# A change to a kernel

A Trainium2 kernel in Tile for eight cores. Each change is traced through the code before it is run; then its result is given, and at the end why.

## The inputs

From the reference program:

~~~python
kernel_name = 'mk_seq_postln_d1_jaxref_r8_0adee2'
~~~

The reference program's inputs, by name, type and shape, before any split over the cores:

~~~text
L0_attn_x: bfloat16 [4, 1024, 128]
L0_attn_Wq: bfloat16 [128, 128]
L0_attn_Wk: bfloat16 [128, 128]
L0_attn_Wv: bfloat16 [128, 128]
L0_attn_Wo: bfloat16 [128, 128]
L0_attn_Wg1: bfloat16 [128, 8]
L0_attn_Wg2: bfloat16 [8, 128]
L0_attn_ln_w: bfloat16 [128]
L0_attn_ln_b: bfloat16 [128]
L0_ffn_gate_w: bfloat16 [128, 8]
L0_ffn_Wg: bfloat16 [8, 128, 352]
L0_ffn_Wu: bfloat16 [8, 128, 352]
L0_ffn_Wd: bfloat16 [8, 352, 128]
L0_ffn_Sg: bfloat16 [128, 176]
L0_ffn_Su: bfloat16 [128, 176]
L0_ffn_Sd: bfloat16 [176, 128]
~~~

## The kernel

This version passes the check below.

~~~python
import numpy as np
import ml_dtypes
import concourse.bass as bass
import concourse.tile as tile
from concourse import mybir
from concourse.libnrt import (
    PhysicalAddress,
    get_dma_mask_from_physical,
    logical_to_physical_core_id,
)
BF = mybir.dt.bfloat16
FH = mybir.dt.float16
F32 = mybir.dt.float32
U32 = mybir.dt.uint32
ACT = mybir.ActivationFunctionType
ALU = mybir.AluOpType
EPS = 1e-5
NE = 8
NI = 352
NG = 2
TG = 256
NCH = 2
SC = 64.0
def input_shard_spec():
    return {"L0_attn_x": (("core_a", "core_b"), None, None)}
def _rope_tables():
    d = 8
    inv = 1.0 / 10000.0 ** (np.arange(0, d, 2, dtype=np.float32) / np.float32(d))
    pos = np.arange(1024, dtype=np.float32)
    ang = (pos[:, None] * inv[None, :].astype(np.float32)).astype(np.float32)
    cos = np.concatenate([np.cos(ang), np.cos(ang)], axis=-1)
    sin = np.concatenate([-np.sin(ang), np.sin(ang)], axis=-1)
    t = np.stack([cos, sin], axis=0).reshape(2, 2, 4, 128, 8) / 8.0
    own = t.transpose(1, 3, 0, 2, 4)
    pre = np.stack([np.zeros_like(own[0]), own[0]])
    t = np.stack([pre, own], axis=2).reshape(256, 128)
    return np.ascontiguousarray(t).astype(np.float16)
def _consts():
    ident = np.eye(128, dtype=np.float32)
    m = np.arange(128) % 64
    causal = (np.arange(64)[None, :] >= m[:, None]).astype(np.float32)
    p = np.arange(128)
    bd = (p[:, None] // 8 == p[None, :] // 8).astype(np.float32)
    cen = ident - 1.0 / 128
    return np.concatenate([ident, causal, bd, cen], axis=1).astype(np.float16)
def _identb():
    return np.eye(128, dtype=np.float32).astype(ml_dtypes.bfloat16)
def _consts32():
    p = np.arange(128)
    maskj = (((p[:, None] % 32) // 8) == np.arange(4)[None, :]).astype(np.float32)
    half = np.stack([(p < 64) * 0.5, (p >= 64) * 0.5], axis=1).astype(np.float32)
    iota8 = np.tile(np.arange(8, dtype=np.float32)[None, :], (128, 1))
    return np.concatenate([maskj, half, iota8], axis=1).astype(np.float32)
def kernel(tc, ins, outs):
    nc = tc.nc
    out = outs[0]
    x = ins["L0_attn_x"]
    Wq, Wk, Wv, Wo = (ins["L0_attn_" + n] for n in ("Wq", "Wk", "Wv", "Wo"))
    Wg1, Wg2 = ins["L0_attn_Wg1"], ins["L0_attn_Wg2"]
    ln_w, ln_b = ins["L0_attn_ln_w"], ins["L0_attn_ln_b"]
    gate_w = ins["L0_ffn_gate_w"]
    Wg, Wu, Wd = ins["L0_ffn_Wg"], ins["L0_ffn_Wu"], ins["L0_ffn_Wd"]
    Sg, Su, Sd = ins["L0_ffn_Sg"], ins["L0_ffn_Su"], ins["L0_ffn_Sd"]
    rope_d = nc.inline_tensor(_rope_tables(), name="rope_tab")
    const_d = nc.inline_tensor(_consts(), name="const_tab")
    identb_d = nc.inline_tensor(_identb(), name="identb_tab")
    const32_d = nc.inline_tensor(_consts32(), name="const32_tab")
    with (
        tc.sbuf_pool(name="w", bufs=1) as wp,
        tc.sbuf_pool(name="a", bufs=2) as ap,
        tc.sbuf_pool(name="h", bufs=4) as hp,
        tc.psum_pool(name="ps", bufs=7) as ps,
        tc.psum_pool(name="pd", bufs=1) as pd,
    ):
        x_all = wp.tile([128, 2, 4, 128], BF, name="x_all")
        rope = wp.tile([128, 2, 2, 4, 8], FH, name="rope")
        cst = wp.tile([128, 448], FH, name="cst")
        identb = wp.tile([128, 128], BF, name="identb")
        cst32 = wp.tile([128, 14], F32, name="cst32")
        wall = wp.tile([128, 384], BF, name="wall")
        w12 = wp.tile([128, 128], FH, name="w12")
        wo_sb = wp.tile([128, 128], BF, name="wo_sb")
        wg1_sb = wp.tile([128, 8], BF, name="wg1_sb")
        wg2_sb = wp.tile([8, 128], BF, name="wg2_sb")
        lnw_sb = wp.tile([128, 1], BF, name="lnw_sb")
        lnb_sb = wp.tile([128, 1], BF, name="lnb_sb")
        gw_sb = wp.tile([128, 8], BF, name="gw_sb")
        wg_sb = wp.tile([128, 24 * 128], BF, name="wg_sb")
        wu_sb = wp.tile([128, 24 * 128], BF, name="wu_sb")
        wd_sb = wp.tile([128, 24, 128], BF, name="wd_sb")
        recv = [wp.tile([128, 8, NCH * 128], BF, name=f"recv{g}") for g in range(NG)]
        warm = wp.tile([128, 1], F32, name="warm")
        nc.vector.memset(warm[:], 0.0)
        nc.sync.dma_start(
            out=x_all[:], in_=x[0].rearrange("(h p c) e -> p h c e", h=2, c=4)
        )
        nc.scalar.dma_start(out=identb[:], in_=identb_d[:, :])
        nc.scalar.activation(warm[:], warm[:], ACT.Silu)
        nc.gpsimd.dma_start(out=wall[:, 0:128], in_=Wq[:, :])
        nc.sync.dma_start(out=wall[:, 128:256], in_=Wk[:, :])
        ppe = nc.tensor.partition_id()
        hpe = ppe % 2
        pid = nc.sync.partition_id()
        nc.scalar.dma_start(out=wall[:, 256:384], in_=Wv[:, :])
        nc.sync.dma_start(
            out=rope[:].rearrange("p a b c e -> p (a b c e)"),
            in_=rope_d[bass.ds((pid % 2) * 128, 128), :],
        )
        nc.gpsimd.dma_start(out=cst[:], in_=const_d[:, :])
        nc.gpsimd.dma_start(out=cst32[:], in_=const32_d[:, :])
        nc.gpsimd.dma_start(out=wg1_sb[:], in_=Wg1[:, :])
        nc.gpsimd.dma_start(out=wg2_sb[:], in_=Wg2[:, :])
        nc.sync.dma_start(out=wo_sb[:], in_=Wo[:, :])
        nc.sync.dma_start(out=lnw_sb[:], in_=ln_w[:].rearrange("(p o) -> p o", o=1))
        nc.sync.dma_start(out=lnb_sb[:], in_=ln_b[:].rearrange("(p o) -> p o", o=1))
        nc.sync.dma_start(out=gw_sb[:], in_=gate_w[:, :])
        nc.vector.memset(wg_sb[:, 176:256], 0.0)
        nc.vector.memset(wu_sb[:, 176:256], 0.0)
        nc.vector.memset(wd_sb[:, 1, :], 0.0)
        nc.sync.dma_start(out=wg_sb[:, 0:176], in_=Sg[:, :])
        nc.sync.dma_start(out=wu_sb[:, 0:176], in_=Su[:, :])
        nc.sync.dma_start(out=wd_sb[:, 0, :], in_=Sd[0:128, :])
        nc.sync.dma_start(out=wd_sb[0:48, 1, :], in_=Sd[128:176, :])
        wdf = Wd[:, :, :].rearrange("e i h -> (e i) h")
        for hlf in range(2):
            es = slice(4 * hlf, 4 * hlf + 4)
            cs = slice(256 + 1408 * hlf, 256 + 1408 * hlf + 1408)
            nc.sync.dma_start(
                out=wg_sb[:, cs].rearrange("p (e i) -> p e i", e=4),
                in_=Wg[es, :, :].rearrange("e p i -> p e i"),
            )
            nc.sync.dma_start(
                out=wu_sb[:, cs].rearrange("p (e i) -> p e i", e=4),
                in_=Wu[es, :, :].rearrange("e p i -> p e i"),
            )
            nc.sync.dma_start(
                out=wd_sb[:, 2 + 11 * hlf : 13 + 11 * hlf, :],
                in_=wdf[1408 * hlf : 1408 * hlf + 1408, :].rearrange("(k p) h -> p k h", p=128),
            )
        ident = cst[:, 0:128]
        causal = cst[:, 128:192]
        bdm = cst[:, 192:320]
        cen = cst[:, 320:448]
        maskj = cst32[:, 0:4]
        half5 = cst32[:, 4:6]
        iota8 = cst32[:, 6:14]
        nhalf = wp.tile([128, 4], F32, name="nhalf")
        nc.gpsimd.memset(nhalf[:], -0.5)
        r1 = [wp.tile([128, NCH, 132], F32, name=f"r1{g}") for g in range(NG)]
        for g in range(NG):
            nc.gpsimd.memset(r1[g][:, :, 128:129], float(np.sqrt(128 * EPS)))
        lnw32 = wp.tile([128, 1], F32, name="lnw32")
        w1f = wp.tile([128, 128], F32, name="w1f")
        cen32 = wp.tile([128, 128], F32, name="cen32")
        nc.gpsimd.tensor_copy(lnw32[:], lnw_sb[:])
        nc.gpsimd.tensor_scalar(
            out=w1f[:], in0=wo_sb[:], scalar1=lnw32[:, 0:1], scalar2=None, op0=ALU.mult
        )
        nc.gpsimd.tensor_copy(cen32[:], cen)
        xflat = x_all[:].rearrange("p h c e -> p (h c e)")
        xT = wp.tile([128, 512], BF, name="xT")
        xpT = wp.tile([128, 512], BF, name="xpT")
        x_ps = ps.tile([128, 4, 128], BF, name="x_ps", tag="mm")
        for c in range(4):
            nc.tensor.transpose(x_ps[:, c, :], xflat[:, bass.ds(hpe * 512 + c * 128, 128)], identb[:])
        for g in range(NG):
            eng = nc.scalar.copy if g else nc.vector.tensor_copy
            eng(
                xT[:, g * TG : (g + 1) * TG].rearrange("e (p c) -> e p c", c=4),
                x_ps[:, :, g * 64 : (g + 1) * 64].rearrange("e c p -> e p c"),
            )
        xp_ps = ps.tile([128, 4, 128], BF, name="xp_ps", tag="mm")
        for c in range(4):
            nc.tensor.transpose(xp_ps[:, c, :], x_all[:, 0, c, :], identb[:])
        nc.vector.tensor_copy(
            xpT[:].rearrange("e (p c) -> e p c", c=4), xp_ps[:].rearrange("e c p -> e p c")
        )
        qk = [wp.tile([128, NCH, 2, 128], FH, name=f"qk{g}") for g in range(NG)]
        v2 = [wp.tile([128, NCH, 2, 128], FH, name=f"v2{g}") for g in range(NG)]
        gt = [wp.tile([128, NCH, 128], FH, name=f"gt{g}") for g in range(NG)]
        qkr = [wp.tile([128, NCH, 2, 128], FH, name=f"qkr{g}") for g in range(NG)]
        def proj(g):
            for c in range(NCH):
                pj = ps.tile([128, 384], F32, name=f"pj{g}{c}", tag="mm")
                o = (g * NCH + c) * 128
                nc.tensor.matmul(pj[:], lhsT=xT[:, o : o + 128], rhs=wall[:], start=True, stop=True)
                nc.scalar.activation(
                    qk[g][:, c].rearrange("p a e -> p (a e)"), pj[:, 0:256], ACT.Silu
                )
                pjs[g].append(pj)
                if g == 1:
                    for c2 in range(2):
                        nc.scalar.activation(
                            v2[g][:, c, c2, :], pj[:, 256:384], ACT.Copy, scale=half5[:, c2 : c2 + 1]
                        )
        pjs = [[], []]
        def v2_dve(g):
            for c in range(NCH):
                nc.vector.tensor_tensor(
                    out=v2[g][:, c],
                    in0=pjs[g][c][:, 256:384].unsqueeze(1).broadcast_to([128, 2, 128]),
                    in1=half5.unsqueeze(2).broadcast_to([128, 2, 128]),
                    op=ALU.mult,
                )
        def rope_apply(dst, src, which, cs, rep, nm):
            nch = cs.stop - cs.start
            cosb = rope[:, which, 0, cs, :].unsqueeze(2).broadcast_to([128, nch, rep, 8])
            sinv = rope[:, which, 1, cs, :]
            ta = wp.tile([128, nch, rep, 8], FH, name="ta" + nm)
            tb = wp.tile([128, nch, rep, 8], FH, name="tb" + nm)
            s3 = src.rearrange("p c (h d) -> p c h d", d=8)
            nc.vector.tensor_tensor(out=ta[:], in0=s3, in1=cosb, op=ALU.mult)
            for hh in range(2):
                nc.vector.tensor_tensor(
                    out=tb[:, :, :, 4 * hh : 4 * hh + 4],
                    in0=s3[:, :, :, 4 - 4 * hh : 8 - 4 * hh],
                    in1=sinv[:, :, 4 * hh : 4 * hh + 4].unsqueeze(2).broadcast_to([128, nch, rep, 4]),
                    op=ALU.mult,
                )
            nc.vector.tensor_tensor(
                out=dst.rearrange("p c (h d) -> p c h d", d=8), in0=ta[:], in1=tb[:], op=ALU.add
            )
        kp = wp.tile([128, 4, 128], FH, name="kp")
        vp = wp.tile([128, 4, 128], FH, name="vp")
        kpr = wp.tile([128, 4, 128], FH, name="kpr")
        def prefix_proj():
            for hf in range(2):
                pp = ps.tile([128, 2, 256], F32, name=f"pp{hf}", tag="mm")
                cs = slice(2 * hf, 2 * hf + 2)
                for c in range(2):
                    o = (2 * hf + c) * 128
                    nc.tensor.matmul(
                        pp[:, c, :], lhsT=xpT[:, o : o + 128], rhs=wall[:, 128:384], start=True, stop=True
                    )
                nc.scalar.activation(kp[:, cs, :], pp[:, :, 0:128], ACT.Silu)
                nc.scalar.activation(vp[:, cs, :], pp[:, :, 128:256], ACT.Copy, scale=0.5)
        aT = wp.tile([128, 128], F32, name="aT")
        w2 = wp.tile([128, 128], FH, name="w2")
        xb = wp.tile([128, 4, 128], F32, name="xb")
        bcol = wp.tile([128, 128], FH, name="bcol")
        def prep_w12():
            w1t_ps = ps.tile([8, 128], BF, name="w1t_ps", tag="mm")
            nc.tensor.transpose(w1t_ps[:], wg1_sb[:], identb[:])
            w1t = wp.tile([8, 128], BF, name="w1t")
            nc.scalar.copy(w1t[:], w1t_ps[:])
            w12_ps = ps.tile([128, 128], F32, name="w12_ps", tag="mm")
            nc.tensor.matmul(w12_ps[:], lhsT=w1t[:], rhs=wg2_sb[:], start=True, stop=True)
            nc.scalar.copy(w12[:], w12_ps[:])
        def gates(g):
            g_ps = ps.tile([128, NCH, 128], F32, name=f"g_ps{g}", tag="mm")
            for c in range(NCH):
                o = (g * NCH + c) * 128
                nc.tensor.matmul(
                    g_ps[:, c, :], lhsT=xT[:, o : o + 128], rhs=w12[:], start=True, stop=True
                )
            nc.scalar.activation(gt[g][:], g_ps[:], ACT.Tanh, scale=0.5)
        def prep_wo():
            aT_ps = ps.tile([128, 128], F32, name="aT_ps", tag="mm")
            nc.tensor.matmul(aT_ps[:], lhsT=w1f[:], rhs=cen32[:], start=True, stop=True)
            nc.scalar.copy(aT[:], aT_ps[:])
            b_ps = ps.tile([128, 1], F32, name="b_ps", tag="mm")
            nc.tensor.matmul(b_ps[:], lhsT=wo_sb[:], rhs=lnb_sb[:], start=True, stop=True)
            nc.scalar.copy(bcol[:], b_ps[:, 0:1].broadcast_to([128, 128]))
        def prep_wo2():
            w2_ps = ps.tile([128, 128], F32, name="w2_ps", tag="mm")
            nc.tensor.matmul(w2_ps[:], lhsT=aT[:], rhs=cen32[:], start=True, stop=True)
            nc.scalar.activation(w2[:], w2_ps[:], ACT.Copy, scale=SC)
            xb_ps = ps.tile([128, 4, 128], F32, name="xb_ps", tag="mm")
            for c in range(4):
                nc.tensor.matmul(
                    xb_ps[:, c, :], lhsT=xT[:, c * 128 : (c + 1) * 128], rhs=cen,
                    start=(c == 0), stop=False,
                )
                nc.tensor.matmul(
                    xb_ps[:, c, :], lhsT=bcol[:], rhs=cen, start=False, stop=(c == 3)
                )
            nc.scalar.copy(xb[:], xb_ps[:])
        x2T = [wp.tile([128, TG], FH, name=f"x2T{g}") for g in range(NG)]
        cw = [wp.tile([128, NCH, 8], FH, name=f"cw{g}") for g in range(NG)]
        xc = [wp.tile([128, 8, TG], FH, name=f"xc{g}") for g in range(NG)]
        def attn_a(g):
            rope_apply(
                qkr[g][:].rearrange("p c a e -> p c (a e)"),
                qk[g][:].rearrange("p c a e -> p c (a e)"),
                1,
                slice(2 * g, 2 * g + 2),
                32,
                f"o{g}",
            )
            yield
            t_ps = ps.tile([128, 2, NCH, 128], FH, name=f"t_ps{g}", tag="mm")
            qkT = ap.tile([128, 2, TG], FH, name=f"qkT{g}", tag="qkT")
            qbd = ap.tile([128, 4, TG], FH, name=f"qbd{g}", tag="qbd")
            for a in range(2):
                for c in range(NCH):
                    nc.tensor.transpose(t_ps[:, a, c, :], qkr[g][:, c, a, :], ident)
            for a in range(2):
                nc.scalar.copy(qkT[:, a, :], t_ps[:, a].rearrange("p c n -> p (c n)"))
            yield
            for j in range(4):
                nc.vector.tensor_scalar(
                    out=qbd[:, j, :], in0=qkT[:, 0, :], scalar1=maskj[:, j : j + 1], scalar2=None, op0=ALU.mult
                )
            yield
            em = ap.tile([128, 4, NCH, 4, 64], FH, name=f"em{g}", tag="em")
            def energy(r):
                rows = slice(32 * r, 32 * r + 32)
                e_ps = ps.tile([128, NCH, 4, 64], F32, name=f"e_ps{g}{r}", tag="mm")
                for c in range(NCH):
                    for c2 in range(2):
                        o = c * 128 + c2 * 64
                        nc.tensor.matmul(
                            e_ps[64 * c2 : 64 * c2 + 64, c, :, :],
                            lhsT=qkT[rows, 1, o : o + 64],
                            rhs=qbd[rows, :, o : o + 64],
                            start=True,
                            stop=True,
                        )
                cb = causal.unsqueeze(1).broadcast_to([128, 8, 64])
                src = e_ps[:].rearrange("p c j n -> p (c j) n")
                eng = nc.vector
                if r == 0 or (g == 1 and r == 1):
                    et = ap.tile([128, 8, 64], FH, name=f"et{g}{r}", tag="et")
                    nc.scalar.copy(et[:], src)
                    src = et[:]
                    if r == 0:
                        eng = nc.gpsimd
                eng.tensor_tensor(
                    out=em[:, r].rearrange("p c j n -> p (c j) n"), in0=src, in1=cb, op=ALU.mult
                )
            for r in range(4):
                energy(r)
                yield
            s_ps = ps.tile([128, 4, 32], F32, name=f"s_ps{g}", tag="mm")
            terms = [(kpr[:, c], vp[:, c], 4) for c in range(4)]
            for gg in range(g):
                terms += [(qkr[gg][:, c, 1], v2[gg][:, c, c2], 4) for c in range(NCH) for c2 in range(2)]
            terms += [(qkr[g][:, i // 2, 1], v2[g][:, i // 2, i % 2], 3 - i) for i in range(3)]
            for i, (kk, vv, n) in enumerate(terms):
                for r in range(4):
                    rows = slice(32 * r, 32 * r + 32)
                    nc.tensor.matmul(
                        s_ps[rows, 4 - n :, :],
                        lhsT=kk[:, rows],
                        rhs=vv[:, rows].unsqueeze(1).broadcast_to([128, n, 32]),
                        start=(i == 0),
                        stop=(i == len(terms) - 1),
                    )
            s_sb = ap.tile([128, 4, 32], FH, name=f"s_sb{g}", tag="s_sb")
            nc.scalar.copy(s_sb[:], s_ps[:])
            yield
            s_bd = ap.tile([128, 4, 4, 32], FH, name=f"s_bd{g}", tag="s_bd")
            nc.vector.tensor_tensor(
                out=s_bd[:],
                in0=s_sb[:].unsqueeze(2).broadcast_to([128, 4, 4, 32]),
                in1=bdm.rearrange("p (r e) -> p r e", r=4).unsqueeze(1).broadcast_to([128, 4, 4, 32]),
                op=ALU.mult,
            )
            yield
            og = ap.tile([128, NCH, 128], FH, name=f"og{g}", tag="og")
            o_ps = ps.tile([128, NCH, 128], F32, name=f"o_ps{g}", tag="mm")
            for c in range(NCH):
                for c2 in range(2):
                    o = c * 128 + c2 * 64
                    nc.tensor.matmul(
                        o_ps[64 * c2 : 64 * c2 + 64, c, :],
                        lhsT=qkT[:, 0, o : o + 64],
                        rhs=s_bd[:, 2 * c + c2].rearrange("p r e -> p (r e)"),
                        start=(c == 0),
                        stop=False,
                    )
            hs = [4 * r + j for r in ((1, 2, 3, 0) if g == 0 else (2, 3, 0, 1)) for j in range(4)]
            for h in hs:
                for c in range(NCH):
                    for c2 in range(2):
                        nc.tensor.matmul(
                            o_ps[64 * c2 : 64 * c2 + 64, c, 8 * h : 8 * h + 8],
                            lhsT=em[:, h // 4, c, h % 4, :],
                            rhs=v2[g][:, c, c2, 8 * h : 8 * h + 8],
                            start=False,
                            stop=(h == hs[-1] and c == NCH - 1),
                        )
            yield
            nc.vector.scalar_tensor_tensor(
                out=og[:], in0=gt[g][:], scalar=1.0, in1=o_ps[:], op0=ALU.add, op1=ALU.mult
            )
            ogT_ps = ps.tile([128, NCH, 128], FH, name=f"ogT_ps{g}", tag="mm")
            for c in range(NCH):
                nc.tensor.transpose(ogT_ps[:, c, :], og[:, c, :], ident)
            ogT = ap.tile([128, TG], FH, name=f"ogT{g}", tag="ogT")
            nc.scalar.copy(ogT[:], ogT_ps[:].rearrange("p c n -> p (c n)"))
            rs1 = ln_rs(lambda c: og[:, c, :], f"a{g}", SC * SC)[1]
            yield
            y_ps = ps.tile([128, NCH, 128], F32, name=f"y_ps{g}", tag="mm")
            for c in range(NCH):
                nc.tensor.matmul(
                    y_ps[:, c, :], lhsT=ogT[:, c * 128 : (c + 1) * 128], rhs=w2[:], start=True, stop=True
                )
            yield
            ss = ap.tile([128, NCH], F32, name=f"ss{g}", tag="ss")
            sq = ap.tile([128, NCH, 132], BF, name=f"sq{g}", tag="sq")
            rs2 = ap.tile([128, NCH], F32, name=f"rs2{g}", tag="rs2")
            for c in range(NCH):
                nc.vector.scalar_tensor_tensor(
                    out=r1[g][:, c, 0:128],
                    in0=y_ps[:, c, :],
                    scalar=rs1[:, c : c + 1],
                    in1=xb[:, g * NCH + c, :],
                    op0=ALU.mult,
                    op1=ALU.add,
                )
                nc.scalar.activation(
                    sq[:, c, 0:129], r1[g][:, c, 0:129], ACT.Square,
                    scale=float(1.0 / np.sqrt(128.0)), accum_out=ss[:, c : c + 1],
                )
            nc.gpsimd.tensor_tensor(out=rs2[:], in0=ss[:], in1=nhalf[:, 0:NCH], op=ALU.pow)
            yield
            x2 = ap.tile([128, NCH, 128], FH, name=f"x2{g}", tag="x2")
            x2T_ps = ps.tile([128, NCH, 128], FH, name=f"x2T_ps{g}", tag="mm")
            for c in range(NCH):
                nc.scalar.activation(x2[:, c, :], r1[g][:, c, 0:128], ACT.Copy, scale=rs2[:, c : c + 1])
                nc.tensor.transpose(x2T_ps[:, c, :], x2[:, c, :], ident)
            nc.scalar.copy(
                x2T[g][:].rearrange("f (ch p) -> f ch p", ch=2),
                x2T_ps[:].rearrange("f c (n ch) -> f ch (c n)", ch=2),
            )
            l_ps = ps.tile([128, NCH, 8], F32, name=f"l_ps{g}", tag="mm")
            for c in range(NCH):
                nc.tensor.matmul(
                    l_ps[:, c, :], lhsT=x2T[g][:, c * 128 : (c + 1) * 128], rhs=gw_sb[:], start=True, stop=True
                )
            attn_state[g] = l_ps
        attn_state = {}
        def attn_b(g, xoff):
            l_ps = attn_state[g]
            lg = ap.tile([128, NCH, 8], F32, name=f"lg{g}", tag="lg")
            nc.vector.tensor_copy(lg[:], l_ps[:])
            mx = ap.tile([128, NCH, 8], F32, name=f"mx{g}", tag="mx")
            ix = ap.tile([128, NCH, 8], U32, name=f"ix{g}", tag="ix")
            for c in range(NCH):
                nc.vector.max(out=mx[:, c, :], in_=lg[:, c, :])
            dl = ap.tile([128, NCH], F32, name=f"dl{g}", tag="dl")
            nc.gpsimd.tensor_tensor(out=dl[:], in0=mx[:, :, 0], in1=mx[:, :, 1], op=ALU.subtract)
            th = ap.tile([128, NCH], F32, name=f"th{g}", tag="th")
            nc.scalar.activation(th[:], dl[:], ACT.Tanh, scale=0.5)
            pr = ap.tile([128, NCH, 2], F32, name=f"pr{g}", tag="pr")
            nc.gpsimd.tensor_scalar(out=pr[:, :, 0], in0=th[:], scalar1=0.5, scalar2=0.5, op0=ALU.mult, op1=ALU.add)
            nc.gpsimd.tensor_scalar(out=pr[:, :, 1], in0=th[:], scalar1=-0.5, scalar2=0.5, op0=ALU.mult, op1=ALU.add)
            for c in range(NCH):
                nc.vector.max_index(out=ix[:, c, :], in_max=mx[:, c, :], in_values=lg[:, c, :])
            ixf = ap.tile([128, NCH, 2], F32, name=f"ixf{g}", tag="ixf")
            nc.vector.tensor_copy(ixf[:], ix[:, :, 0:2])
            eq = ap.tile([128, NCH, 2, 8], F32, name=f"eq{g}", tag="eq")
            nc.vector.tensor_tensor(
                out=eq[:],
                in0=ixf[:].unsqueeze(3).broadcast_to([128, NCH, 2, 8]),
                in1=iota8.unsqueeze(1).unsqueeze(1).broadcast_to([128, NCH, 2, 8]),
                op=ALU.is_equal,
            )
            nc.vector.tensor_tensor(
                out=eq[:], in0=eq[:], in1=pr[:].unsqueeze(3).broadcast_to([128, NCH, 2, 8]), op=ALU.mult
            )
            nc.vector.tensor_tensor(out=cw[g][:], in0=eq[:, :, 0, :], in1=eq[:, :, 1, :], op=ALU.add)
            yield
            for ep in range(4):
                cb_ps = ps.tile([128, 2, TG], F32, name=f"cb{g}{ep}", tag="mm")
                for k in range(2):
                    for c in range(NCH):
                        nc.tensor.matmul(
                            cb_ps[:, k, c * 128 : (c + 1) * 128],
                            lhsT=cw[g][:, c, 2 * ep + k : 2 * ep + k + 1].broadcast_to([128, 128]),
                            rhs=ident,
                            start=True,
                            stop=True,
                        )
                src, eng = cb_ps[:], nc.vector
                if ep in xoff:
                    cbs = ap.tile([128, 2, TG], FH, name=f"cbs{g}{ep}", tag="cbs")
                    nc.scalar.copy(cbs[:], cb_ps[:])
                    src, eng = cbs[:], nc.gpsimd
                eng.tensor_tensor(
                    out=xc[g][:, 2 * ep : 2 * ep + 2, :],
                    in0=src,
                    in1=x2T[g][:].unsqueeze(1).broadcast_to([128, 2, TG]),
                    op=ALU.mult,
                )
                yield
        def ln_rs(src, nm, vscale):
            st = ap.tile([128, NCH, 6], F32, name="st" + nm, tag="st")
            mv = ap.tile([128, NCH, 2], F32, name="mv" + nm, tag="mv")
            rs = ap.tile([128, NCH], F32, name="rs" + nm, tag="rs")
            for c in range(NCH):
                nc.vector.bn_stats(st[:, c, :], src(c))
            for c in range(NCH):
                nc.vector.bn_aggr(mv[:, c, :], st[:, c, :])
            ve = ap.tile([128, NCH], F32, name="ve" + nm, tag="ve")
            nc.vector.tensor_scalar(
                out=ve[:], in0=mv[:, :, 1], scalar1=float(vscale), scalar2=EPS, op0=ALU.mult, op1=ALU.add
            )
            nc.gpsimd.tensor_tensor(out=rs[:], in0=ve[:], in1=nhalf[:, 0:NCH], op=ALU.pow)
            return mv, rs
        res = [wp.tile([128, NCH, 128], BF, name=f"res{g}") for g in range(NG)]
        def moe(g, off):
            d_ps = None
            pend = []
            def down():
                nonlocal d_ps
                i0, ht = pend.pop(0)
                if i0 == 0:
                    d_ps = pd.tile([128, NCH, 128], F32, name=f"d{g}", tag="d")
                    for c in range(NCH):
                        nc.tensor.matmul(
                            d_ps[:, c, :], lhsT=x2T[g][:, c * 128 : (c + 1) * 128], rhs=ident,
                            start=(c == 0), stop=False,
                        )
                for k in range(2):
                    for c in range(NCH):
                        nc.tensor.matmul(
                            d_ps[:, c, :],
                            lhsT=ht[:, k, c * 128 : (c + 1) * 128],
                            rhs=wd_sb[:, i0 + k, :],
                            start=False,
                            stop=(i0 + k == 23 and c == NCH - 1),
                        )
            for pi in range(12):
                gp = ps.tile([128, 2, TG], F32, name=f"gp{g}{pi}", tag="mm")
                up = ps.tile([128, 2, TG], F32, name=f"up{g}{pi}", tag="mm")
                for k in range(2):
                    i = 2 * pi + k
                    nc.tensor.matmul(
                        gp[:, k, :], lhsT=wg_sb[:, i * 128 : (i + 1) * 128], rhs=x2T[g][:], start=True, stop=True
                    )
                for k in range(2):
                    i = 2 * pi + k
                    wu_i = wu_sb[:, i * 128 : (i + 1) * 128]
                    if i < 2:
                        nc.tensor.matmul(up[:, k, :], lhsT=wu_i, rhs=x2T[g][:], start=True, stop=True)
                        continue
                    e0 = (i - 2) * 128 // NI
                    e1 = ((i - 1) * 128 - 1) // NI
                    nc.tensor.matmul(up[:, k, :], lhsT=wu_i, rhs=xc[g][:, e1, :], start=True, stop=True)
                    if e0 != e1:
                        b = e1 * NI - (i - 2) * 128
                        nc.tensor.matmul(
                            up[0:b, k, :], lhsT=wu_i[:, 0:b], rhs=xc[g][:, e0, :], start=True, stop=True
                        )
                sg = hp.tile([128, 2, TG], BF, name=f"sg{g}{pi}", tag=f"sg{g}")
                nc.scalar.activation(sg[:], gp[:], ACT.Silu)
                ht = hp.tile([128, 2, TG], BF, name=f"ht{g}{pi}", tag=f"ht{g}")
                if pi in off:
                    us = hp.tile([128, 2, TG], BF, name=f"us{g}{pi}", tag="us")
                    nc.scalar.copy(us[:], up[:])
                    nc.gpsimd.tensor_tensor(out=ht[:], in0=us[:], in1=sg[:], op=ALU.mult)
                else:
                    nc.vector.tensor_tensor(out=ht[:], in0=up[:], in1=sg[:], op=ALU.mult)
                pend.append((2 * pi, ht))
                if len(pend) > 2:
                    down()
                yield
            while pend:
                down()
            mv3, rs3 = ln_rs(lambda c: d_ps[:, c, :], f"c{g}", 1.0)
            for c in range(NCH):
                nc.vector.tensor_scalar(
                    out=res[g][:, c, :], in0=d_ps[:, c, :], scalar1=mv3[:, c, 0:1], scalar2=rs3[:, c : c + 1],
                    op0=ALU.subtract, op1=ALU.mult,
                )
        out_f = out[:, :, :].rearrange("b n e -> (b n) e")
        o4 = out_f.rearrange("(r g p c) e -> g p r (c e)", r=8, g=NG, c=NCH)
        def send(cc, g):
            nc.sync.dma_start(out=o4[g][:, 0, :], in_=res[g][:].rearrange("p c e -> p (c e)"))
            for arm in tc.SwitchCoreId([mybir.EngineType.Pool], n=128):
                rank = arm.logical % 8
                base = logical_to_physical_core_id(arm.logical - rank)
                tgt = PhysicalAddress.from_phys(base)
                if rank:
                    cc.remote_dma(
                        recv[g][:, rank, :],
                        res[g][:].rearrange("p c e -> p (c e)"),
                        remote_sem=cc.sems[g],
                        pid=tgt.pnc,
                        routing_id=tgt.rid,
                        dma_engine_mask=get_dma_mask_from_physical(arm.pa.phys, base),
                    )
                else:
                    if g == 0:
                        cc.wait_entry_barrier(synchronizes=[recv[0][:]])
                    tot = 0
                    for r in range(1, 8):
                        src = logical_to_physical_core_id(arm.logical + r)
                        tot += get_dma_mask_from_physical(src, base).bit_count()
                    cc.wait_inc(cc.sems[g], tot, acquire=[recv[g][:]])
            nc.sync.dma_start(out=o4[g][:, 1:8, :], in_=recv[g][:, 1:8, :])
        def drain(gen):
            for _ in gen:
                pass
        def step(gen, n=1):
            for _ in range(n):
                if next(gen, "end") == "end":
                    return False
            return True
        a0, a1 = attn_a(0), attn_a(1)
        b0, b1 = attn_b(0, (2, 3)), attn_b(1, (1, 2, 3))
        proj(0)
        prefix_proj()
        step(a0)
        step(a0)
        rope_apply(kpr[:], kp[:], 0, slice(0, 4), 16, "p")
        step(a0)
        v2_dve(0)
        prep_w12()
        step(a0)
        step(a0)
        step(a0)
        step(a0)
        step(a0)
        gates(0)
        step(a0)
        step(a0)
        prep_wo()
        prep_wo2()
        drain(a0)
        step(b0)
        proj(1)
        drain(b0)
        gates(1)
        drain(a1)
        drain(b1)
        for g in range(NG):
            nc.gpsimd.memset(recv[g][:], 0.0)
        with tc.collective(
            replica_groups=[list(range(8))], shared_outs=[r[:] for r in recv], sems=NG
        ) as cc:
            m0, m1 = moe(0, ()), moe(1, ())
            drain(m0)
            send(cc, 0)
            drain(m1)
            send(cc, 1)
~~~

## The check

Each version is built for the chip and then run in the instruction-level simulator with its race detector on. The run must end, and the outputs must be finite and agree with the reference within bounds. A version can fail by a data race, a semaphore race, a deadlock, NaN or inf, wrong values, a read of memory that it has not written, or a refusal by the build. The simulator fills memory that was never written with NaN and refuses most reads of bytes that still belong to an earlier tile. Tile gives a tile its slot at its first write; tiles of one tag take their slots in the order in which the code first writes them, while other ready work may be reordered; a deadlock over slots is found when the kernel is built. The race detector takes semaphore waits and drains, with what follows from them, as order. Queue order serves between TensorE's matmuls and transposes, except in the row-tile case below; on another engine it does not order a compute instruction's write after an earlier compute instruction's read, whatever the distance. It also counts as data races, when nothing orders them, two engines on one PSUM bank and 32-partition quadrant, reads included; two matmuls from different row tiles of one tiling mode into one bank and quadrant; and two Pool instructions in which different Q7 cores both read or both write the same 16 partitions, the cores being counted from each operand's start partition. A wait on an engine's compute instruction covers its earlier compute instructions. Most reads of SBUF or PSUM bytes last written under another tensor's name are refused, padding included.

## Change 1, to the kernel above

~~~diff
--- before.py
+++ after.py
@@ -69,9 +69,11 @@
         tc.sbuf_pool(name="w", bufs=1) as wp,
         tc.sbuf_pool(name="a", bufs=2) as ap,
         tc.sbuf_pool(name="h", bufs=4) as hp,
-        tc.psum_pool(name="ps", bufs=7) as ps,
+        tc.psum_pool(name="px", bufs=4) as px,
+        tc.psum_pool(name="py", bufs=3) as py,
         tc.psum_pool(name="pd", bufs=1) as pd,
     ):
+        pp_ = [px, py]
         x_all = wp.tile([128, 2, 4, 128], BF, name="x_all")
         rope = wp.tile([128, 2, 2, 4, 8], FH, name="rope")
         cst = wp.tile([128, 448], FH, name="cst")
@@ -160,7 +162,7 @@
         xflat = x_all[:].rearrange("p h c e -> p (h c e)")
         xT = wp.tile([128, 512], BF, name="xT")
         xpT = wp.tile([128, 512], BF, name="xpT")
-        x_ps = ps.tile([128, 4, 128], BF, name="x_ps", tag="mm")
+        x_ps = px.tile([128, 4, 128], BF, name="x_ps", tag="mm")
         for c in range(4):
             nc.tensor.transpose(x_ps[:, c, :], xflat[:, bass.ds(hpe * 512 + c * 128, 128)], identb[:])
         for g in range(NG):
@@ -169,7 +171,7 @@
                 xT[:, g * TG : (g + 1) * TG].rearrange("e (p c) -> e p c", c=4),
                 x_ps[:, :, g * 64 : (g + 1) * 64].rearrange("e c p -> e p c"),
             )
-        xp_ps = ps.tile([128, 4, 128], BF, name="xp_ps", tag="mm")
+        xp_ps = py.tile([128, 4, 128], BF, name="xp_ps", tag="mm")
         for c in range(4):
             nc.tensor.transpose(xp_ps[:, c, :], x_all[:, 0, c, :], identb[:])
         nc.vector.tensor_copy(
@@ -181,7 +183,7 @@
         qkr = [wp.tile([128, NCH, 2, 128], FH, name=f"qkr{g}") for g in range(NG)]
         def proj(g):
             for c in range(NCH):
-                pj = ps.tile([128, 384], F32, name=f"pj{g}{c}", tag="mm")
+                pj = pp_[g].tile([128, 384], F32, name=f"pj{g}{c}", tag="mm")
                 o = (g * NCH + c) * 128
                 nc.tensor.matmul(pj[:], lhsT=xT[:, o : o + 128], rhs=wall[:], start=True, stop=True)
                 nc.scalar.activation(
@@ -225,7 +227,7 @@
         kpr = wp.tile([128, 4, 128], FH, name="kpr")
         def prefix_proj():
             for hf in range(2):
-                pp = ps.tile([128, 2, 256], F32, name=f"pp{hf}", tag="mm")
+                pp = py.tile([128, 2, 256], F32, name=f"pp{hf}", tag="mm")
                 cs = slice(2 * hf, 2 * hf + 2)
                 for c in range(2):
                     o = (2 * hf + c) * 128
@@ -239,15 +241,15 @@
         xb = wp.tile([128, 4, 128], F32, name="xb")
         bcol = wp.tile([128, 128], FH, name="bcol")
         def prep_w12():
-            w1t_ps = ps.tile([8, 128], BF, name="w1t_ps", tag="mm")
+            w1t_ps = py.tile([8, 128], BF, name="w1t_ps", tag="mm")
             nc.tensor.transpose(w1t_ps[:], wg1_sb[:], identb[:])
             w1t = wp.tile([8, 128], BF, name="w1t")
             nc.scalar.copy(w1t[:], w1t_ps[:])
-            w12_ps = ps.tile([128, 128], F32, name="w12_ps", tag="mm")
+            w12_ps = py.tile([128, 128], F32, name="w12_ps", tag="mm")
             nc.tensor.matmul(w12_ps[:], lhsT=w1t[:], rhs=wg2_sb[:], start=True, stop=True)
             nc.scalar.copy(w12[:], w12_ps[:])
         def gates(g):
-            g_ps = ps.tile([128, NCH, 128], F32, name=f"g_ps{g}", tag="mm")
+            g_ps = pp_[g].tile([128, NCH, 128], F32, name=f"g_ps{g}", tag="mm")
             for c in range(NCH):
                 o = (g * NCH + c) * 128
                 nc.tensor.matmul(
@@ -255,17 +257,17 @@
                 )
             nc.scalar.activation(gt[g][:], g_ps[:], ACT.Tanh, scale=0.5)
         def prep_wo():
-            aT_ps = ps.tile([128, 128], F32, name="aT_ps", tag="mm")
+            aT_ps = py.tile([128, 128], F32, name="aT_ps", tag="mm")
             nc.tensor.matmul(aT_ps[:], lhsT=w1f[:], rhs=cen32[:], start=True, stop=True)
             nc.scalar.copy(aT[:], aT_ps[:])
-            b_ps = ps.tile([128, 1], F32, name="b_ps", tag="mm")
+            b_ps = py.tile([128, 1], F32, name="b_ps", tag="mm")
             nc.tensor.matmul(b_ps[:], lhsT=wo_sb[:], rhs=lnb_sb[:], start=True, stop=True)
             nc.scalar.copy(bcol[:], b_ps[:, 0:1].broadcast_to([128, 128]))
         def prep_wo2():
-            w2_ps = ps.tile([128, 128], F32, name="w2_ps", tag="mm")
+            w2_ps = py.tile([128, 128], F32, name="w2_ps", tag="mm")
             nc.tensor.matmul(w2_ps[:], lhsT=aT[:], rhs=cen32[:], start=True, stop=True)
             nc.scalar.activation(w2[:], w2_ps[:], ACT.Copy, scale=SC)
-            xb_ps = ps.tile([128, 4, 128], F32, name="xb_ps", tag="mm")
+            xb_ps = py.tile([128, 4, 128], F32, name="xb_ps", tag="mm")
             for c in range(4):
                 nc.tensor.matmul(
                     xb_ps[:, c, :], lhsT=xT[:, c * 128 : (c + 1) * 128], rhs=cen,
@@ -288,24 +290,29 @@
                 f"o{g}",
             )
             yield
-            t_ps = ps.tile([128, 2, NCH, 128], FH, name=f"t_ps{g}", tag="mm")
+            t_ps = pp_[g].tile([128, 2, NCH, 128], FH, name=f"t_ps{g}", tag="mm")
             qkT = ap.tile([128, 2, TG], FH, name=f"qkT{g}", tag="qkT")
             qbd = ap.tile([128, 4, TG], FH, name=f"qbd{g}", tag="qbd")
             for a in range(2):
                 for c in range(NCH):
                     nc.tensor.transpose(t_ps[:, a, c, :], qkr[g][:, c, a, :], ident)
-            for a in range(2):
-                nc.scalar.copy(qkT[:, a, :], t_ps[:, a].rearrange("p c n -> p (c n)"))
-            yield
+            nc.scalar.copy(qkT[:, 1, :], t_ps[:, 1].rearrange("p c n -> p (c n)"))
             for j in range(4):
-                nc.vector.tensor_scalar(
-                    out=qbd[:, j, :], in0=qkT[:, 0, :], scalar1=maskj[:, j : j + 1], scalar2=None, op0=ALU.mult
-                )
+                if j % 2:
+                    nc.scalar.activation(
+                        qbd[:, j, :], t_ps[:, 0].rearrange("p c n -> p (c n)"), ACT.Copy, scale=maskj[:, j : j + 1]
+                    )
+                else:
+                    nc.vector.tensor_scalar(
+                        out=qbd[:, j, :], in0=t_ps[:, 0].rearrange("p c n -> p (c n)"),
+                        scalar1=maskj[:, j : j + 1], scalar2=None, op0=ALU.mult,
+                    )
+            nc.scalar.copy(qkT[:, 0, :], t_ps[:, 0].rearrange("p c n -> p (c n)"))
             yield
             em = ap.tile([128, 4, NCH, 4, 64], FH, name=f"em{g}", tag="em")
             def energy(r):
                 rows = slice(32 * r, 32 * r + 32)
-                e_ps = ps.tile([128, NCH, 4, 64], F32, name=f"e_ps{g}{r}", tag="mm")
+                e_ps = pp_[g].tile([128, NCH, 4, 64], F32, name=f"e_ps{g}{r}", tag="mm")
                 for c in range(NCH):
                     for c2 in range(2):
                         o = c * 128 + c2 * 64
@@ -331,7 +338,7 @@
             for r in range(4):
                 energy(r)
                 yield
-            s_ps = ps.tile([128, 4, 32], F32, name=f"s_ps{g}", tag="mm")
+            s_ps = pp_[g].tile([128, 4, 32], F32, name=f"s_ps{g}", tag="mm")
             terms = [(kpr[:, c], vp[:, c], 4) for c in range(4)]
             for gg in range(g):
                 terms += [(qkr[gg][:, c, 1], v2[gg][:, c, c2], 4) for c in range(NCH) for c2 in range(2)]
@@ -358,18 +365,8 @@
             )
             yield
             og = ap.tile([128, NCH, 128], FH, name=f"og{g}", tag="og")
-            o_ps = ps.tile([128, NCH, 128], F32, name=f"o_ps{g}", tag="mm")
-            for c in range(NCH):
-                for c2 in range(2):
-                    o = c * 128 + c2 * 64
-                    nc.tensor.matmul(
-                        o_ps[64 * c2 : 64 * c2 + 64, c, :],
-                        lhsT=qkT[:, 0, o : o + 64],
-                        rhs=s_bd[:, 2 * c + c2].rearrange("p r e -> p (r e)"),
-                        start=(c == 0),
-                        stop=False,
-                    )
-            hs = [4 * r + j for r in ((1, 2, 3, 0) if g == 0 else (2, 3, 0, 1)) for j in range(4)]
+            o_ps = pp_[g].tile([128, NCH, 128], F32, name=f"o_ps{g}", tag="mm")
+            hs = [4 * r + j for r in ((1, 2, 3, 0) if g == 0 else (2, 3, 1, 0)) for j in range(4)]
             for h in hs:
                 for c in range(NCH):
                     for c2 in range(2):
@@ -377,21 +374,31 @@
                             o_ps[64 * c2 : 64 * c2 + 64, c, 8 * h : 8 * h + 8],
                             lhsT=em[:, h // 4, c, h % 4, :],
                             rhs=v2[g][:, c, c2, 8 * h : 8 * h + 8],
-                            start=False,
-                            stop=(h == hs[-1] and c == NCH - 1),
+                            start=(h == hs[0] and c == 0),
+                            stop=False,
                         )
+            for c in range(NCH):
+                for c2 in range(2):
+                    o = c * 128 + c2 * 64
+                    nc.tensor.matmul(
+                        o_ps[64 * c2 : 64 * c2 + 64, c, :],
+                        lhsT=qkT[:, 0, o : o + 64],
+                        rhs=s_bd[:, 2 * c + c2].rearrange("p r e -> p (r e)"),
+                        start=False,
+                        stop=(c == NCH - 1),
+                    )
             yield
             nc.vector.scalar_tensor_tensor(
                 out=og[:], in0=gt[g][:], scalar=1.0, in1=o_ps[:], op0=ALU.add, op1=ALU.mult
             )
-            ogT_ps = ps.tile([128, NCH, 128], FH, name=f"ogT_ps{g}", tag="mm")
+            ogT_ps = pp_[g].tile([128, NCH, 128], FH, name=f"ogT_ps{g}", tag="mm")
             for c in range(NCH):
                 nc.tensor.transpose(ogT_ps[:, c, :], og[:, c, :], ident)
             ogT = ap.tile([128, TG], FH, name=f"ogT{g}", tag="ogT")
             nc.scalar.copy(ogT[:], ogT_ps[:].rearrange("p c n -> p (c n)"))
             rs1 = ln_rs(lambda c: og[:, c, :], f"a{g}", SC * SC)[1]
             yield
-            y_ps = ps.tile([128, NCH, 128], F32, name=f"y_ps{g}", tag="mm")
+            y_ps = pp_[g].tile([128, NCH, 128], F32, name=f"y_ps{g}", tag="mm")
             for c in range(NCH):
                 nc.tensor.matmul(
                     y_ps[:, c, :], lhsT=ogT[:, c * 128 : (c + 1) * 128], rhs=w2[:], start=True, stop=True
@@ -416,15 +423,20 @@
             nc.gpsimd.tensor_tensor(out=rs2[:], in0=ss[:], in1=nhalf[:, 0:NCH], op=ALU.pow)
             yield
             x2 = ap.tile([128, NCH, 128], FH, name=f"x2{g}", tag="x2")
-            x2T_ps = ps.tile([128, NCH, 128], FH, name=f"x2T_ps{g}", tag="mm")
-            for c in range(NCH):
-                nc.scalar.activation(x2[:, c, :], r1[g][:, c, 0:128], ACT.Copy, scale=rs2[:, c : c + 1])
+            x2T_ps = pp_[g].tile([128, NCH, 128], FH, name=f"x2T_ps{g}", tag="mm")
+            for c in range(NCH):
+                if c == 0:
+                    nc.vector.tensor_scalar(
+                        out=x2[:, c, :], in0=r1[g][:, c, 0:128], scalar1=rs2[:, c : c + 1], scalar2=None, op0=ALU.mult
+                    )
+                else:
+                    nc.scalar.activation(x2[:, c, :], r1[g][:, c, 0:128], ACT.Copy, scale=rs2[:, c : c + 1])
                 nc.tensor.transpose(x2T_ps[:, c, :], x2[:, c, :], ident)
             nc.scalar.copy(
                 x2T[g][:].rearrange("f (ch p) -> f ch p", ch=2),
                 x2T_ps[:].rearrange("f c (n ch) -> f ch (c n)", ch=2),
             )
-            l_ps = ps.tile([128, NCH, 8], F32, name=f"l_ps{g}", tag="mm")
+            l_ps = pp_[g].tile([128, NCH, 8], F32, name=f"l_ps{g}", tag="mm")
             for c in range(NCH):
                 nc.tensor.matmul(
                     l_ps[:, c, :], lhsT=x2T[g][:, c * 128 : (c + 1) * 128], rhs=gw_sb[:], start=True, stop=True
@@ -440,12 +452,9 @@
             for c in range(NCH):
                 nc.vector.max(out=mx[:, c, :], in_=lg[:, c, :])
             dl = ap.tile([128, NCH], F32, name=f"dl{g}", tag="dl")
-            nc.gpsimd.tensor_tensor(out=dl[:], in0=mx[:, :, 0], in1=mx[:, :, 1], op=ALU.subtract)
+            nc.vector.tensor_tensor(out=dl[:], in0=mx[:, :, 0], in1=mx[:, :, 1], op=ALU.subtract)
             th = ap.tile([128, NCH], F32, name=f"th{g}", tag="th")
             nc.scalar.activation(th[:], dl[:], ACT.Tanh, scale=0.5)
-            pr = ap.tile([128, NCH, 2], F32, name=f"pr{g}", tag="pr")
-            nc.gpsimd.tensor_scalar(out=pr[:, :, 0], in0=th[:], scalar1=0.5, scalar2=0.5, op0=ALU.mult, op1=ALU.add)
-            nc.gpsimd.tensor_scalar(out=pr[:, :, 1], in0=th[:], scalar1=-0.5, scalar2=0.5, op0=ALU.mult, op1=ALU.add)
             for c in range(NCH):
                 nc.vector.max_index(out=ix[:, c, :], in_max=mx[:, c, :], in_values=lg[:, c, :])
             ixf = ap.tile([128, NCH, 2], F32, name=f"ixf{g}", tag="ixf")
@@ -457,13 +466,18 @@
                 in1=iota8.unsqueeze(1).unsqueeze(1).broadcast_to([128, NCH, 2, 8]),
                 op=ALU.is_equal,
             )
-            nc.vector.tensor_tensor(
-                out=eq[:], in0=eq[:], in1=pr[:].unsqueeze(3).broadcast_to([128, NCH, 2, 8]), op=ALU.mult
-            )
-            nc.vector.tensor_tensor(out=cw[g][:], in0=eq[:, :, 0, :], in1=eq[:, :, 1, :], op=ALU.add)
+            ea = ap.tile([128, NCH, 8], F32, name=f"ea{g}", tag="ea")
+            eb = ap.tile([128, NCH, 8], F32, name=f"eb{g}", tag="eb")
+            nc.vector.tensor_tensor(out=ea[:], in0=eq[:, :, 0, :], in1=eq[:, :, 1, :], op=ALU.add)
+            nc.vector.tensor_tensor(out=eb[:], in0=eq[:, :, 0, :], in1=eq[:, :, 1, :], op=ALU.subtract)
+            for c in range(NCH):
+                nc.vector.scalar_tensor_tensor(
+                    out=cw[g][:, c, :], in0=eb[:, c, :], scalar=th[:, c : c + 1], in1=ea[:, c, :],
+                    op0=ALU.mult, op1=ALU.add,
+                )
             yield
             for ep in range(4):
-                cb_ps = ps.tile([128, 2, TG], F32, name=f"cb{g}{ep}", tag="mm")
+                cb_ps = pp_[g].tile([128, 2, TG], F32, name=f"cb{g}{ep}", tag="mm")
                 for k in range(2):
                     for c in range(NCH):
                         nc.tensor.matmul(
@@ -473,17 +487,16 @@
                             start=True,
                             stop=True,
                         )
-                src, eng = cb_ps[:], nc.vector
+                xo = xc[g][:, 2 * ep : 2 * ep + 2, :]
+                x2b = x2T[g][:].unsqueeze(1).broadcast_to([128, 2, TG])
                 if ep in xoff:
                     cbs = ap.tile([128, 2, TG], FH, name=f"cbs{g}{ep}", tag="cbs")
-                    nc.scalar.copy(cbs[:], cb_ps[:])
-                    src, eng = cbs[:], nc.gpsimd
-                eng.tensor_tensor(
-                    out=xc[g][:, 2 * ep : 2 * ep + 2, :],
-                    in0=src,
-                    in1=x2T[g][:].unsqueeze(1).broadcast_to([128, 2, TG]),
-                    op=ALU.mult,
-                )
+                    nc.scalar.activation(cbs[:], cb_ps[:], ACT.Copy, scale=0.5)
+                    nc.gpsimd.tensor_tensor(out=xo, in0=cbs[:], in1=x2b, op=ALU.mult)
+                else:
+                    nc.vector.scalar_tensor_tensor(
+                        out=xo, in0=cb_ps[:], scalar=0.5, in1=x2b, op0=ALU.mult, op1=ALU.mult
+                    )
                 yield
         def ln_rs(src, nm, vscale):
             st = ap.tile([128, NCH, 6], F32, name="st" + nm, tag="st")
@@ -500,6 +513,10 @@
             nc.gpsimd.tensor_tensor(out=rs[:], in0=ve[:], in1=nhalf[:, 0:NCH], op=ALU.pow)
             return mv, rs
         res = [wp.tile([128, NCH, 128], BF, name=f"res{g}") for g in range(NG)]
+        def mpool(g, pi):
+            if g == 0:
+                return py if pi >= 8 and pi % 2 else px
+            return py if pi % 2 else px
         def moe(g, off):
             d_ps = None
             pend = []
@@ -523,8 +540,9 @@
                             stop=(i0 + k == 23 and c == NCH - 1),
                         )
             for pi in range(12):
-                gp = ps.tile([128, 2, TG], F32, name=f"gp{g}{pi}", tag="mm")
-                up = ps.tile([128, 2, TG], F32, name=f"up{g}{pi}", tag="mm")
+                pool = mpool(g, pi)
+                gp = pool.tile([128, 2, TG], F32, name=f"gp{g}{pi}", tag="mm")
+                up = pool.tile([128, 2, TG], F32, name=f"up{g}{pi}", tag="mm")
                 for k in range(2):
                     i = 2 * pi + k
                     nc.tensor.matmul(
@@ -602,12 +620,12 @@
         a0, a1 = attn_a(0), attn_a(1)
         b0, b1 = attn_b(0, (2, 3)), attn_b(1, (1, 2, 3))
         proj(0)
+        step(a0)
         prefix_proj()
         step(a0)
-        step(a0)
+        v2_dve(0)
         rope_apply(kpr[:], kp[:], 0, slice(0, 4), 16, "p")
         step(a0)
-        v2_dve(0)
         prep_w12()
         step(a0)
         step(a0)
@@ -615,14 +633,15 @@
         step(a0)
         step(a0)
         gates(0)
+        step(a0)
         step(a0)
         step(a0)
         prep_wo()
         prep_wo2()
         drain(a0)
         step(b0)
+        drain(b0)
         proj(1)
-        drain(b0)
         gates(1)
         drain(a1)
         drain(b1)
~~~

### Trace

1. The hunks in order.
- Pools: `ps` (7 banks) becomes `px` (4) and `py` (3), `pd` keeps 1, `pp_ = [px, py]`.
- `x_ps` goes to `px`. `xp_ps`, `pp`, `w1t_ps`, `w12_ps`, `aT_ps`, `b_ps`, `w2_ps` and `xb_ps` go to `py`. Tiles of group g go to `pp_[g]`.
- `attn_a` transpose stage: `qbd` is made straight from `t_ps[:, 0]` on VectorE and ScalarE, `qkT[:, 1]` is copied first and `qkT[:, 0]` last, and one `yield` is removed.
- `o_ps`: the `em` matmuls come first, the `s_bd` matmuls last, and `start`/`stop` move. The g=1 order becomes (2, 3, 1, 0).
- `x2`: c=0 moves to VectorE.
- Routing: `dl` on VectorE, `pr` removed, new `ea` and `eb`, `cw` formed from `th`.
- `xc`: a factor 0.5 is added on both paths.
- `moe`: `mpool` picks the pool for `gp` and `up`.
- Driver: a `step(a0)` before `prefix_proj`, one removed after it, `v2_dve(0)` earlier, one `step(a0)` added after `gates(0)`, `drain(b0)` before `proj(1)`.

2. PSUM space: 4 + 3 + 1 = 8 banks, one per slot, which is what the Trainium skill gives per partition. The widest tile is `[128, 2, 256]` F32, 2048 bytes, exactly one bank. Space holds.

3. Do slots deadlock early in `px`? First writes are `x_ps`, `pj00`, `pj01`, `t_ps0`, then `e_ps00`. The fifth needs one of the four slots released, such as that of `x_ps`, whose readers are the two `xT` copies, which depend on nothing later. `e_ps01` can take that of `pj00`, whose last reader is in `v2_dve(0)`, traced before the energies. No cycle there. In `py`, `xp_ps`, `pp0`, `pp1` fill three slots, `w1t_ps` waits for `xpT`'s copy, and each later preparation tile is read immediately by ScalarE.

4. Slots in `moe`: for g=0, pi 0 to 7 use `px`, two tiles a trip, so trips 0 and 1 fill four slots and trip 2 waits for trip 0's `sg` and `ht`. On `py`, trips 9 and 11 take 2 then 2 of 3 slots; the second `gp` takes the spare slot and `up` waits for the earlier `gp`, read by `sg`. For g=1, odd trips do the same. `ht` has four slots per tag and `pend` holds at most three, so `down()` frees them in time.

5. The `qbd` operands: ScalarE reads PSUM with `scale=maskj[:, j : j + 1]`, a per-partition F32 column, and VectorE reads the same `t_ps` bank with one PSUM tensor. Do both engines collide on the bank? Tile orders same-bank pairs of two engines within a tensor, so the readers are serialised. The four transposes write 2-byte data of even length into that bank before any of them.

6. `o_ps` bits: `start=(h == hs[0] and c == 0)` fires once for c2=0 (partitions 0–63) and once for c2=1 (64–127). By the Trainium skill's PSUM page each clears the whole bank on its own quadrants only. Every other block then lands on clear bits and overwrites its 8 columns. With 16 heads and c = 0, 1, all 256 columns are written before the `s_bd` matmuls add. For g=0, h runs 4..15 then 0..3. The sums are complete.

7. Routing arithmetic: the old weights were 0.5 + 0.5·th and 0.5 − 0.5·th. The new `cw` is (e0 + e1) + th·(e0 − e1), twice that, and both `xc` branches multiply by 0.5. Equal. `ea`, `eb`, `th` are written before `cw`; operands are SBUF F32, `scalar=th[:, c : c + 1]` is a column.

8. Does the driver still meet each producer before its consumer? The yields of the new `attn_a` are: 1 rope; 2 transposes with `qbd` (its earlier yield is gone); 3 to 6 the energies; 7 `s_ps`; 8 `s_bd`; 9 `o_ps`; 10 `og`, `ogT`, `rs1`; 11 `y_ps`; 12 `r1`, `ss`, `rs2`; then the tail.

9. Driver steps on `a0`: one before `prefix_proj`, one after it, one after `rope_apply(kpr...)`: three, reaching energy 0. After `prep_w12()` the unchanged five `step(a0)` calls run energies 1, 2, 3, `s_ps`, `s_bd`: eight. After `gates(0)` there are three (one added, two kept): `o_ps`, `og`/`ogT`, and the eleventh. The old count was 3 + 5 + 2 = 10 and ended at `o_ps`, because the transpose and `qbd` yields were separate.

10. The other consumers: `kpr` and `vp` are written before step 7, `v2[0]` before step 7, `gt[0]` by `gates(0)` before step 10, and `w12` before `gates(0)`. All are met.

11. What does the eleventh step read? It runs `y_ps = pp_[g].tile(...)` and `nc.tensor.matmul(y_ps[:, c, :], lhsT=ogT[...], rhs=w2[:], start=True, stop=True)` for c = 0, 1. The only writer of `w2` is `nc.scalar.activation(w2[:], w2_ps[:], ACT.Copy, scale=SC)` in `prep_wo2()`, called after these three steps. `w2` is a `wp` tile with no memset, load or other writer.

12. Could Tile turn the order round? Dependencies follow the order in which the code issues accesses, so the later `w2` write is a write after this read. It cannot be scheduled in front of it, and no wait on it exists for `y_ps`. `w2` does not even have a slot, since that comes with the first write. The matmul for g=0 therefore reads 128×128 fp16 values nobody has written.

13. `xb`, also made by `prep_wo2()`, is read in segment 12, which runs in `drain(a0)` after it, so that one is safe. For g=1, `drain(a1)` follows `prep_wo2()`. `proj(1)` and `gates(1)` precede `drain(a1)`, so moving `drain(b0)` costs no producer.

14. Weighing: pools, bits, routing scale and slot order close. The step count does not. With one yield fewer and one step more in total, `y_ps` for group 0 is issued before `w2` exists, on every schedule. Any NaN would be a consequence of that read, so the forecast is a read of never-written memory, whether it is caught when the read is traced or when it runs.

Verdict before the run: it reads memory that it has not written, or goes out of bounds (chance of passing: 3 in 100).

### Result

The version read memory that it had not written, or went out of bounds.

~~~text
concourse.bass_interp.WorkerFailure: Worker process crashed during simulation: 1 (exit code 1), 2 (exit code 1), 3 (exit code 1), 4 (exit code 1), 5 (exit code 1), 6 (exit code 1), 7 (exit code 1), 8 (exit code 1)
Worker 1 raised RuntimeError: Attempt to read data for sbuf tensor w2_203 (id: 45) accessed memory that's uninitialized
(The other workers' errors are in this exception's `raised`, and on stderr.)
~~~

## Trying a fix

Step 11 found it. `w2_203` is the `w2` tile, the `rhs` of the `y_ps0` matmuls; all eight workers fail. The third `step(a0)` after `gates(0)` reaches them before `prep_wo2()`. A repair must leave two steps there, so `drain(a0)` issues `y_ps0` after the write.

~~~diff
--- before.py
+++ after.py
@@ -636,5 +636,4 @@
         step(a0)
         step(a0)
-        step(a0)
         prep_wo()
         prep_wo2()
~~~

Two steps after `gates(0)` end at segment 10, which reads `gt[0]` and `o_ps`, both written. `y_ps0` and the `xb` read then follow `prep_wo2()` inside `drain(a0)`. The preparation tiles use `py` and `y_ps0` uses `px`, so no slot cycle appears, and space stays at eight banks. What remains is a fault hidden behind the early stop, in the moved `o_ps` flags, the routing scale or a race; the recount finds none. Chance of passing: 90 in 100.

The patched version passed the check.

The run confirms that with ten steps before the preparation calls nothing unwritten is read; it was not run on a chip. The patch cures the fault: `w2` is written before `y_ps0` is issued. It gives up the early issue of segment 11. "A repair must leave two steps there" is false: calling `prep_wo()` and `prep_wo2()` before the third step also puts the write first. The other hunks passed together, and none is proven alone.

## Why change 1 failed

The rule, from the message and the check: a tile must be written before it is read, and what counts is the order in which the code issues the two accesses.

The kernel before the change took 10 steps over one more segment and stopped after `o_ps`, two segments short of `y_ps`; that protected it.

A chip would be harmed (not run): by the code, group 0 would multiply `ogT` by whatever SBUF bytes lay there.

The trace in hindsight. Step 9's recount of the driver and step 11's single writer of `w2` decided it; step 12 closed the escape by reordering. The recount holds: 12 yields now, 13 before; 11 steps against 10. Step 14 left open whether the read would be caught "when the read is traced or when it runs": the message shows it arose in simulation, after the build had gone through. The pool slots, `o_ps` flags and 0.5 routing scale, closed in steps 3 to 7, are borne out together by the patched version, which passed with only one step removed. No second fault showed, and no step rested on a left-out line.

To carry over. When a change adds, merges or drops a `yield` in a staged generator, alters the count of `step` calls, or moves a `step` or a producer call, renumber the segments and check that each tile a segment reads is written earlier in the order in which the code issues the accesses, by a call before that step or within the segment itself.
